# A change to a kernel

A Trainium2 kernel in Tile for eight cores. Each change is traced through the code before it is run; then its result is given, and at the end why.

## The inputs

From the reference program:

~~~python
kernel_name = 'mk_rec_standalone_d1_rec_cafcfc'
_drawn_inputs = setup_float32
def setup_float32(seed: int = 0):
    np.random.seed(seed)
    _w = jnp.asarray
    def _rec_inputs():
        import jax
        import jax.numpy as jnp
        _rk = jax.random.key(0)
        r_cin_inputs = 7.22013e-05 + 1.00017 * jax.random.normal(jax.random.fold_in(_rk, 1), (1024, 32, 64), jnp.float32)
        return r_cin_inputs
    r_cin_inputs = _rec_inputs()
    def _L0_rec_setup():
        import jax, jax.numpy as jnp
        import numpy as np
        FIELD = 32
        DIM = 64
        LAYER_SIZE = (128, 128)
        def _cin(x, weights, biases):
            B, F, D = x.shape
            hidden = x
            finals = []
            n_layers = len(weights)
            for i, (w, b) in enumerate(zip(weights, biases)):
                size = w.shape[0]
                z = jnp.einsum('bhd,bfd->bhfd', hidden, x).reshape(B, hidden.shape[1] * F, D)
                y = jnp.einsum('bcd,oc->bod', z, w) + b[None, :, None]
                y = jax.nn.relu(y)
                if i != n_layers - 1:
                    hidden, direct = (y[:, :size // 2, :], y[:, size // 2:, :])
                else:
                    direct = y
                finals.append(direct)
            return jnp.concatenate(finals, axis=1).sum(-1)
        key = jax.random.key(0)
        ks = jax.random.split(key, 5)
        B = 4096
        x = jax.random.normal(ks[0], (B, FIELD, DIM), dtype=jnp.float32)
        field_nums = [FIELD]
        params = {}
        for i, size in enumerate(LAYER_SIZE):
            in_ch = field_nums[-1] * field_nums[0]
            fan = 1.0 / np.sqrt(in_ch)
            params[f'w{i}'] = jax.random.uniform(ks[1 + 2 * i % 4], (size, in_ch), minval=-fan, maxval=fan, dtype=jnp.float32)
            params[f'b{i}'] = jax.random.uniform(ks[2 + 2 * i % 4], (size,), minval=-fan, maxval=fan, dtype=jnp.float32)
            field_nums.append(size // 2)
        return {'cin_inputs': x, 'w0': params['w0'], 'b0': params['b0'], 'w1': params['w1'], 'b1': params['b1']}
    _L0_rec_all = _L0_rec_setup()
    _L0_rec_in = {k: v for k, v in _L0_rec_all.items() if k in ('w0', 'b0', 'w1', 'b1', )}
    del _L0_rec_all
    return {
        "r_cin_inputs": r_cin_inputs,
        "L0_rec_w0": _L0_rec_in["w0"],
        "L0_rec_b0": _L0_rec_in["b0"],
        "L0_rec_w1": _L0_rec_in["w1"],
        "L0_rec_b1": _L0_rec_in["b1"],
    }
def setup_float32(seed=0):
    import zlib
    import numpy as np
    out = dict(_drawn_inputs(seed))
    spreads = {}
    factors = {}
    for name, (base, spread) in spreads.items():
        noise = np.random.default_rng([zlib.crc32(name.encode()), seed]).standard_normal(out[name].shape)
        drawn = base * np.exp(spread * noise) if base else spread * noise
        out[name] = jnp.asarray(drawn.astype(out[name].dtype))
    for name, factor in factors.items():
        out[name] = (out[name] * factor).astype(out[name].dtype)
    return out
def setup_inputs():
    return {k: jnp.asarray(v).astype(jnp.bfloat16) for k, v in setup_float32(0).items()}
~~~

## The kernel

This version passes the check below.

~~~python
import concourse.bass as bass
import concourse.tile as tile
from concourse import mybir
from concourse.masks import make_identity
ACT = mybir.ActivationFunctionType
ALU = mybir.AluOpType
BF = mybir.dt.bfloat16
F32 = mybir.dt.float32
F = 32
D = 64
BLK = 512
HALF = 64
UNITS = [[0], [1], [2, 3], [4, 5], [6, 7]]
def input_shard_spec():
    return {"r_cin_inputs": (("core_a", "core_b", "hbm"), None, None)}
def view(t, offset, dims):
    return bass.AP(t.tensor, t.offset + offset, dims)
def pitch(t):
    return t.ap[0][0]
def kernel(tc, ins, outs):
    nc = tc.nc
    x = ins["r_cin_inputs"]
    w0, b0 = ins["L0_rec_w0"], ins["L0_rec_b0"]
    w1, b1 = ins["L0_rec_w1"], ins["L0_rec_b1"]
    out = outs[0]
    with (
        nc.allow_low_precision(reason="the sum over d stays fp32 in the engine; its one store is the bf16 output"),
        tc.sbuf_pool(name="const", bufs=1) as cst,
        tc.sbuf_pool(name="xa", bufs=2) as xa,
        tc.sbuf_pool(name="z", bufs=3) as zp,
        tc.sbuf_pool(name="h", bufs=3) as hp,
        tc.psum_pool(name="ps1", bufs=2) as ps1,
        tc.psum_pool(name="ps2", bufs=2) as ps2,
        tc.psum_pool(name="pst", bufs=2) as pst,
        tc.tile_pool(name="dram", bufs=1, space=bass.MemoryType.DRAM) as dram,
    ):
        scratch = {}
        def spread(u, engines):
            n = len(UNITS[u])
            xd = dram.tile([2, F, 2, n * BLK], BF, name="xd%d" % u)
            eng = iter(engines)
            for c in range(2):
                for h in range(2):
                    r0 = HALF * h + 8 * UNITS[u][0]
                    next(eng).dma_start(
                        out=xd[c, :, h, :].rearrange("f (b d) -> f b d", d=D),
                        in_=x[r0:r0 + 8 * n].rearrange("b f d -> f b d"))
            scratch[u] = xd
        spread(0, (nc.sync, nc.sync, nc.scalar, nc.scalar))
        w0s = cst.tile([128, F, F], BF, name="w0s")
        nc.sync.dma_start(out=w0s[:].rearrange("o h f -> o (h f)"), in_=w0[:, :])
        w1s = cst.tile([128, 2, F, F], BF, name="w1s")
        nc.sync.dma_start(out=w1s[:].rearrange("o t h f -> o (t h f)"), in_=w1[:, :])
        ident = cst.tile([128, 128], BF, name="ident")
        make_identity(nc, ident[:])
        spread(1, (nc.gpsimd,) * 4)
        b0h = cst.tile([128, 1], BF, name="b0h")
        b0d = cst.tile([128, 1], BF, name="b0d")
        b1t = cst.tile([128, 1], BF, name="b1t")
        nc.gpsimd.dma_start(out=b0h[0:64, :], in_=b0[0:64].unsqueeze(1))
        nc.gpsimd.dma_start(out=b0h[64:128, :], in_=b0[0:64].unsqueeze(1))
        nc.gpsimd.dma_start(out=b0d[0:64, :], in_=b0[64:128].unsqueeze(1))
        nc.gpsimd.dma_start(out=b0d[64:128, :], in_=b0[64:128].unsqueeze(1))
        nc.gpsimd.dma_start(out=b1t[:, :], in_=b1[:].unsqueeze(1))
        for u in range(2, len(UNITS)):
            spread(u, (nc.gpsimd,) * 4)
        loads, squares = {}, {}
        def alloc_unit(u):
            n = len(UNITS[u])
            xd = scratch[u][:].rearrange("c f h n -> (c f) (h n)")
            A = xa.tile([128, 2, n * BLK], BF, name="A%d" % n)
            B = xa.tile([128, 8, 2, n * BLK], BF, name="B%d" % n)
            loads[u] = (xd, A, B)
        def load_A(u, eng):
            xd, A, B = loads[u]
            W = 2 * len(UNITS[u]) * BLK
            eng.dma_start(out=A[:].rearrange("p h n -> p (h n)"),
                          in_=view(xd, 0, [[pitch(xd), F], [0, 4], [1, W]]))
        def load_B(u, k, eng):
            xd, A, B = loads[u]
            W = 2 * len(UNITS[u]) * BLK
            row = pitch(xd)
            eng.dma_start(out=B[:, k].rearrange("p h n -> p (h n)"),
                          in_=view(xd, (4 * k + 1) * row, [[row, F], [row, 4], [1, W]]))
        def load_sq(u, eng):
            xd, A, B = loads[u]
            n = len(UNITS[u])
            XQ = xa.tile([128, BLK], BF, name="XQ")
            SQ = xa.tile([128, BLK], BF, name="SQ")
            g = 64 * n
            eng.dma_start(out=XQ[0:g, :],
                          in_=view(xd, 0, [[BLK, 2 * n], [pitch(xd), F], [1, BLK]]))
            nc.scalar.activation(SQ[0:g, :], XQ[0:g, :], ACT.Square)
            squares[u] = SQ
        alloc_unit(0)
        load_A(0, nc.sync)
        for k in range(4):
            load_B(0, k, nc.scalar if k % 2 == 0 else nc.sync)
        load_sq(0, nc.sync)
        w0e = zp.tile([128, F, 2 * F], BF, name="w0e", tag="z2", bufs=4)
        for half in range(2):
            nc.vector.tensor_add(
                out=w0e[:, :, F * half:F * half + F], in0=w0s[:],
                in1=w0s[:].rearrange("o h f -> o f h"))
        w0g = cst.tile([128, 5, F, 4], BF, name="w0g")
        we = w0e[:]
        pe = pitch(we)
        for k in range(4):
            nc.vector.tensor_copy(
                w0g[:, k], view(we, 4 * k + 1, [[pe, 128], [2 * F + 1, F], [1, 4]]))
        nc.vector.tensor_scalar_mul(w0g[:, 3, :, 3], w0g[:, 3, :, 3], 0.5)
        nc.vector.tensor_copy(
            w0g[:, 4].rearrange("o f q -> o (f q)").rearrange("o (q f) -> o q f", q=4),
            view(w0s[:], 0, [[pitch(w0s[:]), 128], [0, 4], [F + 1, F]]))
        w0T = cst.tile([128, 5, 128], BF, name="w0T")
        pt0 = pst.tile([128, 8, 128], BF, name="pt")
        for k in range(5):
            nc.tensor.transpose(pt0[:, k, :], w0g[:, k].rearrange("o f q -> o (f q)"), ident[:])
        nc.vector.tensor_copy(w0T[:], pt0[:, 0:5, :])
        w1e = zp.tile([128, 2, F, 2 * F], BF, name="w1e", tag="z2", bufs=4)
        w1g = zp.tile([128, 16, F, 4], BF, name="w1g", tag="z2", bufs=4)
        w1T = cst.tile([128, 16, 128], BF, name="w1T")
        def prep_w1():
            we1 = w1e[:]
            p1 = pitch(we1)
            for t in range(2):
                for half in range(2):
                    nc.gpsimd.tensor_copy(w1e[:, t, :, F * half:F * half + F], w1s[:, t])
                pt = pst.tile([128, 8, 128], BF, name="pt")
                for k in range(8):
                    nc.gpsimd.tensor_copy(
                        w1g[:, 8 * t + k],
                        view(we1, 2 * F * F * t + 4 * k + 1, [[p1, 128], [2 * F + 1, F], [1, 4]]))
                    nc.tensor.transpose(
                        pt[:, k, :], w1g[:, 8 * t + k].rearrange("o f q -> o (f q)"), ident[:])
                nc.scalar.activation(w1T[:, 8 * t:8 * t + 8, :], pt[:], ACT.Copy)
        res1 = cst.tile([128, HALF], BF, name="res1")
        res2 = cst.tile([128, 2, HALF], BF, name="res2")
        hid = {}
        def layer1(u, fine=False):
            xd, A, B = loads[u]
            SQ = squares[u]
            n = len(UNITS[u])
            psH, psD, zs = [], [], []
            for i in range(n):
                z = zp.tile([128, 4, 2, BLK], BF, name="z1", bufs=2)
                cols = slice(BLK * i, BLK * i + BLK)
                for k0, kn in ([(k, 1) for k in range(4)] if fine else [(0, 4)]):
                    nc.vector.tensor_tensor(
                        out=z[:, k0:k0 + kn],
                        in0=A[:, :, cols].unsqueeze(1).to_broadcast([128, kn, 2, BLK]),
                        in1=B[:, k0:k0 + kn, :, cols], op=ALU.mult)
                zs.append(z)
                psH.append(ps1.tile([128, BLK], F32, name="psH"))
                psD.append(ps1.tile([128, BLK], F32, name="psD"))
            for i in range(n):
                for k in range(4):
                    for half, pp in ((0, psH[i]), (1, psD[i])):
                        for h in range(2):
                            nc.tensor.matmul(
                                pp[64 * h:64 * h + 64, :],
                                lhsT=w0T[:, k, 64 * half:64 * half + 64],
                                rhs=zs[i][:, k, h, :], start=(k == 0), stop=False,
                                tile_position=(0, 64 * h))
            for half, ps in ((0, psH), (1, psD)):
                for q in range(2 * n):
                    h, i = divmod(q, n)
                    nc.tensor.matmul(
                        ps[i][64 * h:64 * h + 64, :],
                        lhsT=w0T[32 * q:32 * q + 32, 4, 64 * half:64 * half + 64],
                        rhs=SQ[32 * q:32 * q + 32, :], start=False, stop=True,
                        tile_position=(32 * q, 64 * h))
            for i in range(n):
                P = UNITS[u][i]
                Hs = hp.tile([128, BLK], BF, name="Hs")
                nc.scalar.activation(Hs[:], psH[i][:], ACT.Relu, bias=b0h[:])
                hv = Hs[:]
                ph = pitch(hv)
                H = hp.tile([128, 2, 2, BLK], BF, name="H", bufs=3)
                for h in range(2):
                    for t in range(2):
                        nc.sync.dma_start(
                            out=H[:, h, t, :],
                            in_=view(hv, (64 * h + 32 * t) * ph, [[ph, 32], [0, 4], [1, BLK]]))
                hid[P] = H
            for i in range(n):
                P = UNITS[u][i]
                junk = hp.tile([128, BLK], BF, name="junk")
                for j in range(8):
                    nc.scalar.activation(
                        junk[:, D * j:D * j + D], psD[i][:, D * j:D * j + D], ACT.Relu, bias=b0d[:],
                        accum_out=res1[:, 8 * P + j:8 * P + j + 1])
        def finish2(P, h, acc):
            junk = hp.tile([128, BLK], BF, name="junk2")
            for j in range(8):
                nc.scalar.activation(
                    junk[:, D * j:D * j + D], acc[:, D * j:D * j + D], ACT.Relu, bias=b1t[:],
                    accum_out=res2[:, h, 8 * P + j:8 * P + j + 1])
        def layer2(u, i, steps):
            xd, A, B = loads[u]
            P = UNITS[u][i]
            H = hid[P]
            cols = slice(BLK * i, BLK * i + BLK)
            acc, done = {}, {0: 0, 1: 0}
            for h, t, k0, kn in steps:
                if h not in acc:
                    acc[h] = ps2.tile([128, BLK], F32, name="acc")
                z = zp.tile([128, 8, BLK], BF, name="z2", tag="z2", bufs=4)
                nc.vector.tensor_tensor(
                    out=z[:, 0:kn],
                    in0=H[:, h, t, :].unsqueeze(1).to_broadcast([128, kn, BLK]),
                    in1=B[:, k0:k0 + kn, h, cols], op=ALU.mult)
                for k in range(kn):
                    nc.tensor.matmul(
                        acc[h][:], lhsT=w1T[:, 8 * t + k0 + k, :], rhs=z[:, k, :],
                        start=(done[h] == 0), stop=(done[h] == 15))
                    done[h] += 1
                if done[h] == 16:
                    finish2(P, h, acc[h])
        early = [(h, t, k0, 4) for k0 in (0, 4) for h in range(2) for t in range(2)]
        plain = [(h, t, 0, 8) for h in range(2) for t in range(2)]
        def load_rest(u, ks, eng=None):
            for k in ks:
                load_B(u, k, eng or nc.sync)
        alloc_unit(1)
        load_A(1, nc.sync)
        load_rest(1, range(4))
        load_sq(1, nc.sync)
        layer1(0, fine=True)
        prep_w1()
        load_rest(0, range(4, 8))
        layer1(1)
        load_rest(1, range(4, 8))
        def load_unit(u):
            alloc_unit(u)
            load_A(u, nc.sync)
            load_rest(u, range(8))
            load_sq(u, nc.sync)
        load_unit(2)
        layer2(0, 0, early)
        layer1(2)
        layer2(1, 0, plain)
        load_unit(3)
        layer2(2, 0, plain)
        layer1(3)
        layer2(2, 1, plain)
        load_unit(4)
        layer2(3, 0, plain)
        layer1(4)
        layer2(3, 1, plain)
        layer2(4, 0, plain)
        layer2(4, 1, plain)
        mine = cst.tile([128, 192], BF, name="mine")
        pt = pst.tile([128, 192], BF, name="pt")
        for h in range(2):
            nc.tensor.transpose(
                pt[64 * h:64 * h + 64, 0:64], res1[64 * h:64 * h + 64, :],
                ident[64 * h:64 * h + 64, 64 * h:64 * h + 64])
        nc.tensor.transpose(pt[:, 64:192], res2[:].rearrange("o h p -> o (h p)"), ident[:])
        nc.vector.tensor_copy(mine[:], pt[:])
        every = cst.tile([128, 8, 192], BF, name="every")
        with tc.collective(replica_groups=[list(range(8))], shared_outs=[every[:]], sems=1) as cc:
            (recv,) = cc.sems
            cc.remote_dma_broadcast_einops(every[:], mine[:], remote_sem=recv, repeat="R p f -> S p R f")
            cc.wait_inc(recv, 16, acquire=[every[:]])
        nc.sync.dma_start(out=out.rearrange("(r b) o -> b r o", r=8), in_=every[:])
~~~

## The check

Each version is built for the chip and then run in the instruction-level simulator with its race detector on. The run must end, and the outputs must be finite and agree with the reference within bounds. A version can fail by a data race, a semaphore race, a deadlock, NaN or inf, wrong values, a read of memory that it has not written, or a refusal by the build. The simulator fills memory that was never written with NaN and refuses most reads of bytes that still belong to an earlier tile. Tile gives a tile its slot at its first write; tiles of one tag take their slots in the order in which the code first writes them, while other ready work may be reordered; a deadlock over slots is found when the kernel is built.

## Change 1, to the kernel above

~~~diff
--- before.py
+++ after.py
@@ -4,19 +4,26 @@
 from concourse.masks import make_identity
 ACT = mybir.ActivationFunctionType
 ALU = mybir.AluOpType
+ENG = mybir.EngineType
 BF = mybir.dt.bfloat16
 F32 = mybir.dt.float32
 F = 32
 D = 64
 BLK = 512
 HALF = 64
-UNITS = [[0], [1], [2, 3], [4, 5], [6, 7]]
+NR = [4, 4, 8, 16, 16, 8, 8]
+R0 = [sum(NR[:u]) for u in range(len(NR))]
+LAST = len(NR) - 1
+NE = R0[LAST]
 def input_shard_spec():
     return {"r_cin_inputs": (("core_a", "core_b", "hbm"), None, None)}
 def view(t, offset, dims):
     return bass.AP(t.tensor, t.offset + offset, dims)
 def pitch(t):
     return t.ap[0][0]
+def pieces(u):
+    n = max(1, NR[u] // 8)
+    return n, NR[u] * D // n
 def kernel(tc, ins, outs):
     nc = tc.nc
     x = ins["r_cin_inputs"]
@@ -27,33 +34,193 @@
         nc.allow_low_precision(reason="the sum over d stays fp32 in the engine; its one store is the bf16 output"),
         tc.sbuf_pool(name="const", bufs=1) as cst,
         tc.sbuf_pool(name="xa", bufs=2) as xa,
-        tc.sbuf_pool(name="z", bufs=3) as zp,
-        tc.sbuf_pool(name="h", bufs=3) as hp,
+        tc.sbuf_pool(name="z", bufs=2) as zp,
+        tc.sbuf_pool(name="h", bufs=2) as hp,
         tc.psum_pool(name="ps1", bufs=2) as ps1,
         tc.psum_pool(name="ps2", bufs=2) as ps2,
         tc.psum_pool(name="pst", bufs=2) as pst,
         tc.tile_pool(name="dram", bufs=1, space=bass.MemoryType.DRAM) as dram,
+        tc.manual_schedule(engines={ENG.SP, ENG.PE, ENG.Activation, ENG.DVE, ENG.Pool}),
     ):
-        scratch = {}
+        scratch, loads, squares, hid = {}, {}, {}, {}
         def spread(u, engines):
-            n = len(UNITS[u])
-            xd = dram.tile([2, F, 2, n * BLK], BF, name="xd%d" % u)
+            n = NR[u]
+            xd = dram.tile([2, F, 2, n * D], BF, name="xd%d" % u)
             eng = iter(engines)
             for c in range(2):
                 for h in range(2):
-                    r0 = HALF * h + 8 * UNITS[u][0]
+                    r0 = HALF * h + R0[u]
                     next(eng).dma_start(
                         out=xd[c, :, h, :].rearrange("f (b d) -> f b d", d=D),
-                        in_=x[r0:r0 + 8 * n].rearrange("b f d -> f b d"))
+                        in_=x[r0:r0 + n].rearrange("b f d -> f b d"))
             scratch[u] = xd
-        spread(0, (nc.sync, nc.sync, nc.scalar, nc.scalar))
+        def alloc_unit(u):
+            W = NR[u] * D
+            xd = scratch[u][:].rearrange("c f h n -> (c f) (h n)")
+            A = xa.tile([128, 2, W], BF, name="A%d" % u, tag="A", bufs=3)
+            B = xa.tile([128, 8, 2, W], BF, name="B%d" % u, tag="B", bufs=3)
+            loads[u] = (xd, A, B)
+        def load_A(u, eng):
+            xd, A, B = loads[u]
+            eng.dma_start(out=A[:].rearrange("p h n -> p (h n)"),
+                          in_=view(xd, 0, [[pitch(xd), F], [0, 4], [1, 2 * NR[u] * D]]))
+        def load_B(u, ks, engines):
+            xd, A, B = loads[u]
+            row = pitch(xd)
+            for k, eng in zip(ks, engines):
+                eng.dma_start(
+                    out=B[:, k].rearrange("p h n -> p (h n)"),
+                    in_=view(xd, (4 * k + 1) * row, [[row, F], [row, 4], [1, 2 * NR[u] * D]]))
+        def load_sq(u, eng):
+            xd, A, B = loads[u]
+            n, w = pieces(u)
+            XQ = xa.tile([128, BLK], BF, name="XQ")
+            SQ = xa.tile([128, BLK], BF, name="SQ")
+            g = 64 * n
+            eng.dma_start(out=XQ[0:g, 0:w], in_=view(xd, 0, [[w, 2 * n], [pitch(xd), F], [1, w]]))
+            squares[u] = (XQ, SQ)
+        def load_unit(u, eng):
+            alloc_unit(u)
+            load_A(u, eng)
+            load_B(u, range(4), [eng] * 4)
+            load_sq(u, eng)
+            load_B(u, range(4, 8), [eng] * 4)
+        def layer1(u, heng, fine=False):
+            xd, A, B = loads[u]
+            XQ, SQ = squares[u]
+            n, w = pieces(u)
+            g = 64 * n
+            psH, psD, zs = [], [], []
+            for i in range(n):
+                z = zp.tile([128, 4, 2, w], BF, name="z1", tag="z1", bufs=2)
+                cols = slice(w * i, w * i + w)
+                for k0, kn in ([(k, 1) for k in range(4)] if fine else [(0, 4)]):
+                    nc.vector.tensor_tensor(
+                        out=z[:, k0:k0 + kn],
+                        in0=A[:, :, cols].unsqueeze(1).to_broadcast([128, kn, 2, w]),
+                        in1=B[:, k0:k0 + kn, :, cols], op=ALU.mult)
+                zs.append(z)
+                psH.append(ps1.tile([128, BLK], F32, name="psH"))
+                psD.append(ps1.tile([128, BLK], F32, name="psD"))
+            nc.scalar.activation(SQ[0:g, 0:w], XQ[0:g, 0:w], ACT.Square)
+            for i in range(n):
+                for k in range(4):
+                    for half, pp in ((0, psH[i]), (1, psD[i])):
+                        for h in range(2):
+                            nc.tensor.matmul(
+                                pp[64 * h:64 * h + 64, 0:w],
+                                lhsT=w0T[:, k, 64 * half:64 * half + 64],
+                                rhs=zs[i][:, k, h, :], start=(k == 0), stop=False,
+                                tile_position=(0, 64 * h))
+            for half, ps in ((0, psH), (1, psD)):
+                for q in range(2 * n):
+                    h, i = divmod(q, n)
+                    nc.tensor.matmul(
+                        ps[i][64 * h:64 * h + 64, 0:w],
+                        lhsT=w0T[32 * q:32 * q + 32, 4, 64 * half:64 * half + 64],
+                        rhs=SQ[32 * q:32 * q + 32, 0:w], start=False, stop=True,
+                        tile_position=(32 * q, 64 * h))
+            for i in range(n):
+                Hs = hp.tile([128, w], BF, name="Hs", tag="Hs", bufs=3)
+                nc.scalar.activation(Hs[:], psH[i][:, 0:w], ACT.Relu, bias=b0h[:])
+                hv = Hs[:]
+                ph = pitch(hv)
+                H = hp.tile([128, 2, 2, w], BF, name="H", tag="H", bufs=3)
+                for h in range(2):
+                    for t in range(2):
+                        heng.dma_start(
+                            out=H[:, h, t, :],
+                            in_=view(hv, (64 * h + 32 * t) * ph, [[ph, 32], [0, 4], [1, w]]))
+                hid[u, i] = H
+            rows = NR[u] // n
+            for i in range(n):
+                r, col = res1[u == LAST], R0[u] * (u != LAST) + rows * i
+                junk = hp.tile([128, BLK], BF, name="junk", bufs=1)
+                for j in range(rows):
+                    nc.scalar.activation(
+                        junk[:, D * j:D * j + D], psD[i][:, D * j:D * j + D], ACT.Relu, bias=b0d[:],
+                        accum_out=r[:, col + j:col + j + 1])
+        def finish2(u, i, h, acc, j0, rows):
+            n, w = pieces(u)
+            r, col = res2[u == LAST], R0[u] * (u != LAST) + (w // D) * i + j0
+            junk = hp.tile([128, BLK], BF, name="junk2", bufs=1)
+            for j in range(rows):
+                nc.scalar.activation(
+                    junk[:, D * j:D * j + D], acc[:, D * j:D * j + D], ACT.Relu, bias=b1t[:],
+                    accum_out=r[:, h, col + j:col + j + 1])
+        def products2(u, i, h, t, k0, kn):
+            xd, A, B = loads[u]
+            n, w = pieces(u)
+            z = zp.tile([128, kn, w], BF, name="z2", tag="z2", bufs=4)
+            nc.vector.tensor_tensor(
+                out=z[:],
+                in0=hid[u, i][:, h, t, :].unsqueeze(1).to_broadcast([128, kn, w]),
+                in1=B[:, k0:k0 + kn, h, w * i:w * i + w], op=ALU.mult)
+            return z
+        def layer2(u, i, h):
+            n, w = pieces(u)
+            acc = ps2.tile([128, BLK], F32, name="acc")
+            for t in range(2):
+                z = products2(u, i, h, t, 0, 8)
+                for k in range(8):
+                    nc.tensor.matmul(
+                        acc[:, 0:w], lhsT=w1T[:, 8 * t + k, :], rhs=z[:, k, :],
+                        start=(t == 0 and k == 0), stop=(t == 1 and k == 7))
+            finish2(u, i, h, acc, 0, w // D)
+        def layer2_early(u):
+            n, w = pieces(u)
+            acc = [ps2.tile([128, BLK], F32, name="acc") for h in range(2)]
+            for k0 in (0, 4):
+                for h in range(2):
+                    for t in range(2):
+                        z = products2(u, 0, h, t, k0, 4)
+                        for k in range(4):
+                            nc.tensor.matmul(
+                                acc[h][:, 0:w], lhsT=w1T[:, 8 * t + k0 + k, :], rhs=z[:, k, :],
+                                start=(t == 0 and k0 == 0 and k == 0),
+                                stop=(t == 1 and k0 == 4 and k == 3))
+            for h in range(2):
+                finish2(u, 0, h, acc[h], 0, w // D)
+        def layer2_last(u, i, h):
+            n, w = pieces(u)
+            z = [products2(u, i, h, t, 0, 8) for t in range(2)]
+            for part, tag in ((0, "psH"), (1, "psD")):
+                c = w // 2
+                acc = ps1.tile([128, BLK], F32, name=tag)
+                for t in range(2):
+                    for k in range(8):
+                        nc.tensor.matmul(
+                            acc[:, 0:c], lhsT=w1T[:, 8 * t + k, :],
+                            rhs=z[t][:, k, c * part:c * part + c],
+                            start=(t == 0 and k == 0), stop=(t == 1 and k == 7))
+                finish2(u, i, h, acc, c // D * part, c // D)
+        def gather(r1, r2, rows, r0, name):
+            pt = pst.tile([rows, 2, 192], BF, name="pt")
+            for h in range(2):
+                nc.tensor.transpose(
+                    pt[:, h, 0:64], r1[64 * h:64 * h + 64, :],
+                    ident[64 * h:64 * h + 64, 64 * h:64 * h + 64])
+                nc.tensor.transpose(pt[:, h, 64:192], r2[:, h, :], ident[:])
+            mine = cst.tile([rows, 2, 192], BF, name="mine" + name)
+            nc.vector.tensor_copy(mine[:], pt[:])
+            every = cst.tile([rows, 8, 2, 192], BF, name="every" + name)
+            with tc.collective(replica_groups=[list(range(8))], shared_outs=[every[:]], sems=1) as cc:
+                (recv,) = cc.sems
+                cc.remote_dma_broadcast_einops(
+                    every[:].rearrange("p r h o -> p r (h o)"), mine[:].rearrange("p h o -> p (h o)"),
+                    remote_sem=recv, repeat="R p f -> S p R f")
+                cc.wait_inc(recv, 16, acquire=[every[:]])
+            nc.sync.dma_start(
+                out=out.rearrange("(rh b) o -> b rh o", b=HALF)[r0:r0 + rows],
+                in_=every[:].rearrange("p r h o -> p (r h) o"))
+        spread(0, (nc.sync, nc.scalar, nc.sync, nc.scalar))
         w0s = cst.tile([128, F, F], BF, name="w0s")
         nc.sync.dma_start(out=w0s[:].rearrange("o h f -> o (h f)"), in_=w0[:, :])
-        w1s = cst.tile([128, 2, F, F], BF, name="w1s")
-        nc.sync.dma_start(out=w1s[:].rearrange("o t h f -> o (t h f)"), in_=w1[:, :])
+        w1s = cst.tile([128, 2 * F, F], BF, name="w1s")
+        nc.sync.dma_start(out=w1s[:].rearrange("o h f -> o (h f)"), in_=w1[:, :])
+        spread(1, (nc.gpsimd,) * 4)
         ident = cst.tile([128, 128], BF, name="ident")
         make_identity(nc, ident[:])
-        spread(1, (nc.gpsimd,) * 4)
         b0h = cst.tile([128, 1], BF, name="b0h")
         b0d = cst.tile([128, 1], BF, name="b0d")
         b1t = cst.tile([128, 1], BF, name="b1t")
@@ -62,205 +229,80 @@
         nc.gpsimd.dma_start(out=b0d[0:64, :], in_=b0[64:128].unsqueeze(1))
         nc.gpsimd.dma_start(out=b0d[64:128, :], in_=b0[64:128].unsqueeze(1))
         nc.gpsimd.dma_start(out=b1t[:, :], in_=b1[:].unsqueeze(1))
-        for u in range(2, len(UNITS)):
+        for u in range(2, len(NR)):
             spread(u, (nc.gpsimd,) * 4)
-        loads, squares = {}, {}
-        def alloc_unit(u):
-            n = len(UNITS[u])
-            xd = scratch[u][:].rearrange("c f h n -> (c f) (h n)")
-            A = xa.tile([128, 2, n * BLK], BF, name="A%d" % n)
-            B = xa.tile([128, 8, 2, n * BLK], BF, name="B%d" % n)
-            loads[u] = (xd, A, B)
-        def load_A(u, eng):
-            xd, A, B = loads[u]
-            W = 2 * len(UNITS[u]) * BLK
-            eng.dma_start(out=A[:].rearrange("p h n -> p (h n)"),
-                          in_=view(xd, 0, [[pitch(xd), F], [0, 4], [1, W]]))
-        def load_B(u, k, eng):
-            xd, A, B = loads[u]
-            W = 2 * len(UNITS[u]) * BLK
-            row = pitch(xd)
-            eng.dma_start(out=B[:, k].rearrange("p h n -> p (h n)"),
-                          in_=view(xd, (4 * k + 1) * row, [[row, F], [row, 4], [1, W]]))
-        def load_sq(u, eng):
-            xd, A, B = loads[u]
-            n = len(UNITS[u])
-            XQ = xa.tile([128, BLK], BF, name="XQ")
-            SQ = xa.tile([128, BLK], BF, name="SQ")
-            g = 64 * n
-            eng.dma_start(out=XQ[0:g, :],
-                          in_=view(xd, 0, [[BLK, 2 * n], [pitch(xd), F], [1, BLK]]))
-            nc.scalar.activation(SQ[0:g, :], XQ[0:g, :], ACT.Square)
-            squares[u] = SQ
         alloc_unit(0)
         load_A(0, nc.sync)
-        for k in range(4):
-            load_B(0, k, nc.scalar if k % 2 == 0 else nc.sync)
-        load_sq(0, nc.sync)
-        w0e = zp.tile([128, F, 2 * F], BF, name="w0e", tag="z2", bufs=4)
-        for half in range(2):
-            nc.vector.tensor_add(
-                out=w0e[:, :, F * half:F * half + F], in0=w0s[:],
-                in1=w0s[:].rearrange("o h f -> o f h"))
-        w0g = cst.tile([128, 5, F, 4], BF, name="w0g")
-        we = w0e[:]
-        pe = pitch(we)
-        for k in range(4):
-            nc.vector.tensor_copy(
-                w0g[:, k], view(we, 4 * k + 1, [[pe, 128], [2 * F + 1, F], [1, 4]]))
-        nc.vector.tensor_scalar_mul(w0g[:, 3, :, 3], w0g[:, 3, :, 3], 0.5)
-        nc.vector.tensor_copy(
-            w0g[:, 4].rearrange("o f q -> o (f q)").rearrange("o (q f) -> o q f", q=4),
-            view(w0s[:], 0, [[pitch(w0s[:]), 128], [0, 4], [F + 1, F]]))
+        load_B(0, range(4), (nc.scalar, nc.sync, nc.scalar, nc.sync))
+        load_sq(0, nc.scalar)
+        alloc_unit(1)
+        load_A(1, nc.sync)
+        load_B(1, range(4), (nc.sync,) * 4)
+        load_sq(1, nc.sync)
+        load_B(0, range(4, 8), (nc.sync,) * 4)
+        load_B(1, range(4, 8), (nc.sync,) * 4)
+        w0e = zp.tile([128, F, 48], BF, name="w0e", tag="z2", bufs=4)
+        w0f = w0s[:].rearrange("o h f -> o f h")
+        nc.vector.tensor_add(out=w0e[:, :, 0:32], in0=w0s[:], in1=w0f)
+        nc.vector.tensor_add(out=w0e[:, :, 32:48], in0=w0s[:, :, 0:16], in1=w0f[:, :, 0:16])
+        we, p0 = w0e[:], pitch(w0e[:])
+        twice = view(we, 16, [[p0, 128], [49, F]])
+        nc.vector.tensor_scalar_mul(twice, twice, 0.5)
+        w0g = cst.tile([128, 5, 128], BF, name="w0g")
+        nc.vector.tensor_copy(w0g[:, 0:4].rearrange("o k (f q) -> o k f q", q=4),
+                              view(we, 1, [[p0, 128], [4, 4], [49, F], [1, 4]]))
+        nc.vector.tensor_copy(w0g[:, 4].rearrange("o (q f) -> o q f", q=4),
+                              view(w0s[:], 0, [[pitch(w0s[:]), 128], [0, 4], [F + 1, F]]))
         w0T = cst.tile([128, 5, 128], BF, name="w0T")
         pt0 = pst.tile([128, 8, 128], BF, name="pt")
         for k in range(5):
-            nc.tensor.transpose(pt0[:, k, :], w0g[:, k].rearrange("o f q -> o (f q)"), ident[:])
-        nc.vector.tensor_copy(w0T[:], pt0[:, 0:5, :])
-        w1e = zp.tile([128, 2, F, 2 * F], BF, name="w1e", tag="z2", bufs=4)
-        w1g = zp.tile([128, 16, F, 4], BF, name="w1g", tag="z2", bufs=4)
+            nc.tensor.transpose(pt0[:, k, :], w0g[:, k], ident[:])
+        nc.scalar.activation(w0T[:], pt0[:, 0:5, :], ACT.Copy)
+        w1e = zp.tile([128, 2 * F, 2, F], BF, name="w1e", tag="z2", bufs=4)
+        nc.vector.tensor_copy(w1e[:], w1s[:].unsqueeze(2).to_broadcast([128, 2 * F, 2, F]))
+        w1g = zp.tile([128, 16, 128], BF, name="w1g", tag="z2", bufs=4)
         w1T = cst.tile([128, 16, 128], BF, name="w1T")
+        for t in range(2):
+            nc.vector.tensor_copy(
+                w1g[:, 8 * t:8 * t + 8].rearrange("o k (f q) -> o k f q", q=4),
+                view(w1e[:], 2 * F * F * t + 1, [[pitch(w1e[:]), 128], [4, 8], [2 * F + 1, F], [1, 4]]))
         def prep_w1():
-            we1 = w1e[:]
-            p1 = pitch(we1)
             for t in range(2):
-                for half in range(2):
-                    nc.gpsimd.tensor_copy(w1e[:, t, :, F * half:F * half + F], w1s[:, t])
                 pt = pst.tile([128, 8, 128], BF, name="pt")
                 for k in range(8):
-                    nc.gpsimd.tensor_copy(
-                        w1g[:, 8 * t + k],
-                        view(we1, 2 * F * F * t + 4 * k + 1, [[p1, 128], [2 * F + 1, F], [1, 4]]))
-                    nc.tensor.transpose(
-                        pt[:, k, :], w1g[:, 8 * t + k].rearrange("o f q -> o (f q)"), ident[:])
+                    nc.tensor.transpose(pt[:, k, :], w1g[:, 8 * t + k], ident[:])
                 nc.scalar.activation(w1T[:, 8 * t:8 * t + 8, :], pt[:], ACT.Copy)
-        res1 = cst.tile([128, HALF], BF, name="res1")
-        res2 = cst.tile([128, 2, HALF], BF, name="res2")
-        hid = {}
-        def layer1(u, fine=False):
-            xd, A, B = loads[u]
-            SQ = squares[u]
-            n = len(UNITS[u])
-            psH, psD, zs = [], [], []
-            for i in range(n):
-                z = zp.tile([128, 4, 2, BLK], BF, name="z1", bufs=2)
-                cols = slice(BLK * i, BLK * i + BLK)
-                for k0, kn in ([(k, 1) for k in range(4)] if fine else [(0, 4)]):
-                    nc.vector.tensor_tensor(
-                        out=z[:, k0:k0 + kn],
-                        in0=A[:, :, cols].unsqueeze(1).to_broadcast([128, kn, 2, BLK]),
-                        in1=B[:, k0:k0 + kn, :, cols], op=ALU.mult)
-                zs.append(z)
-                psH.append(ps1.tile([128, BLK], F32, name="psH"))
-                psD.append(ps1.tile([128, BLK], F32, name="psD"))
-            for i in range(n):
-                for k in range(4):
-                    for half, pp in ((0, psH[i]), (1, psD[i])):
-                        for h in range(2):
-                            nc.tensor.matmul(
-                                pp[64 * h:64 * h + 64, :],
-                                lhsT=w0T[:, k, 64 * half:64 * half + 64],
-                                rhs=zs[i][:, k, h, :], start=(k == 0), stop=False,
-                                tile_position=(0, 64 * h))
-            for half, ps in ((0, psH), (1, psD)):
-                for q in range(2 * n):
-                    h, i = divmod(q, n)
-                    nc.tensor.matmul(
-                        ps[i][64 * h:64 * h + 64, :],
-                        lhsT=w0T[32 * q:32 * q + 32, 4, 64 * half:64 * half + 64],
-                        rhs=SQ[32 * q:32 * q + 32, :], start=False, stop=True,
-                        tile_position=(32 * q, 64 * h))
-            for i in range(n):
-                P = UNITS[u][i]
-                Hs = hp.tile([128, BLK], BF, name="Hs")
-                nc.scalar.activation(Hs[:], psH[i][:], ACT.Relu, bias=b0h[:])
-                hv = Hs[:]
-                ph = pitch(hv)
-                H = hp.tile([128, 2, 2, BLK], BF, name="H", bufs=3)
-                for h in range(2):
-                    for t in range(2):
-                        nc.sync.dma_start(
-                            out=H[:, h, t, :],
-                            in_=view(hv, (64 * h + 32 * t) * ph, [[ph, 32], [0, 4], [1, BLK]]))
-                hid[P] = H
-            for i in range(n):
-                P = UNITS[u][i]
-                junk = hp.tile([128, BLK], BF, name="junk")
-                for j in range(8):
-                    nc.scalar.activation(
-                        junk[:, D * j:D * j + D], psD[i][:, D * j:D * j + D], ACT.Relu, bias=b0d[:],
-                        accum_out=res1[:, 8 * P + j:8 * P + j + 1])
-        def finish2(P, h, acc):
-            junk = hp.tile([128, BLK], BF, name="junk2")
-            for j in range(8):
-                nc.scalar.activation(
-                    junk[:, D * j:D * j + D], acc[:, D * j:D * j + D], ACT.Relu, bias=b1t[:],
-                    accum_out=res2[:, h, 8 * P + j:8 * P + j + 1])
-        def layer2(u, i, steps):
-            xd, A, B = loads[u]
-            P = UNITS[u][i]
-            H = hid[P]
-            cols = slice(BLK * i, BLK * i + BLK)
-            acc, done = {}, {0: 0, 1: 0}
-            for h, t, k0, kn in steps:
-                if h not in acc:
-                    acc[h] = ps2.tile([128, BLK], F32, name="acc")
-                z = zp.tile([128, 8, BLK], BF, name="z2", tag="z2", bufs=4)
-                nc.vector.tensor_tensor(
-                    out=z[:, 0:kn],
-                    in0=H[:, h, t, :].unsqueeze(1).to_broadcast([128, kn, BLK]),
-                    in1=B[:, k0:k0 + kn, h, cols], op=ALU.mult)
-                for k in range(kn):
-                    nc.tensor.matmul(
-                        acc[h][:], lhsT=w1T[:, 8 * t + k0 + k, :], rhs=z[:, k, :],
-                        start=(done[h] == 0), stop=(done[h] == 15))
-                    done[h] += 1
-                if done[h] == 16:
-                    finish2(P, h, acc[h])
-        early = [(h, t, k0, 4) for k0 in (0, 4) for h in range(2) for t in range(2)]
-        plain = [(h, t, 0, 8) for h in range(2) for t in range(2)]
-        def load_rest(u, ks, eng=None):
-            for k in ks:
-                load_B(u, k, eng or nc.sync)
-        alloc_unit(1)
-        load_A(1, nc.sync)
-        load_rest(1, range(4))
-        load_sq(1, nc.sync)
-        layer1(0, fine=True)
+        res1 = [cst.tile([128, NE], BF, name="res1e"), cst.tile([128, HALF - NE], BF, name="res1l")]
+        res2 = [cst.tile([128, 2, NE], BF, name="res2e"), cst.tile([128, 2, HALF - NE], BF, name="res2l")]
+        layer1(0, nc.scalar, fine=True)
         prep_w1()
-        load_rest(0, range(4, 8))
-        layer1(1)
-        load_rest(1, range(4, 8))
-        def load_unit(u):
-            alloc_unit(u)
-            load_A(u, nc.sync)
-            load_rest(u, range(8))
-            load_sq(u, nc.sync)
-        load_unit(2)
-        layer2(0, 0, early)
-        layer1(2)
-        layer2(1, 0, plain)
-        load_unit(3)
-        layer2(2, 0, plain)
-        layer1(3)
-        layer2(2, 1, plain)
-        load_unit(4)
-        layer2(3, 0, plain)
-        layer1(4)
-        layer2(3, 1, plain)
-        layer2(4, 0, plain)
-        layer2(4, 1, plain)
-        mine = cst.tile([128, 192], BF, name="mine")
-        pt = pst.tile([128, 192], BF, name="pt")
-        for h in range(2):
-            nc.tensor.transpose(
-                pt[64 * h:64 * h + 64, 0:64], res1[64 * h:64 * h + 64, :],
-                ident[64 * h:64 * h + 64, 64 * h:64 * h + 64])
-        nc.tensor.transpose(pt[:, 64:192], res2[:].rearrange("o h p -> o (h p)"), ident[:])
-        nc.vector.tensor_copy(mine[:], pt[:])
-        every = cst.tile([128, 8, 192], BF, name="every")
-        with tc.collective(replica_groups=[list(range(8))], shared_outs=[every[:]], sems=1) as cc:
-            (recv,) = cc.sems
-            cc.remote_dma_broadcast_einops(every[:], mine[:], remote_sem=recv, repeat="R p f -> S p R f")
-            cc.wait_inc(recv, 16, acquire=[every[:]])
-        nc.sync.dma_start(out=out.rearrange("(r b) o -> b r o", r=8), in_=every[:])
+        layer1(1, nc.scalar)
+        load_unit(2, nc.sync)
+        load_unit(3, nc.sync)
+        layer2_early(0)
+        layer2(1, 0, 0)
+        layer1(2, nc.gpsimd)
+        load_unit(4, nc.sync)
+        layer2(1, 0, 1)
+        layer2(2, 0, 0)
+        layer1(3, nc.gpsimd)
+        load_unit(5, nc.sync)
+        layer2(2, 0, 1)
+        layer2(3, 0, 0)
+        layer2(3, 0, 1)
+        layer1(4, nc.gpsimd)
+        load_unit(6, nc.sync)
+        layer2(3, 1, 0)
+        layer2(3, 1, 1)
+        layer2(4, 0, 0)
+        layer1(5, nc.gpsimd)
+        layer2(4, 0, 1)
+        layer2(4, 1, 0)
+        layer1(6, nc.gpsimd)
+        layer2(4, 1, 1)
+        layer2(5, 0, 0)
+        layer2(5, 0, 1)
+        layer2(6, 0, 0)
+        gather(res1[0], res2[0], NE, 0, "e")
+        layer2_last(6, 0, 1)
+        gather(res1[1], res2[1], HALF - NE, NE, "l")
~~~

### Trace

1. Hunks in order.
   - Constants: `UNITS` becomes `NR=[4,4,8,16,16,8,8]`, so R0=[0,4,8,16,32,48,56], LAST=6, NE=56. `pieces` gives n,w = 1,256; 1,256; 1,512; 2,512; 2,512; 1,512; 1,512.
   - Pools: z and h drop to 2, with explicit tags. `tc.manual_schedule` covers five engines.
   - Tags A and B get 3 slots. Square moves into `layer1`. H DMAs go to scalar (units 0 and 1) or gpsimd.
   - Layer 2 splits into `layer2`, `layer2_early` and `layer2_last`, the last using tags psH and psD.
   - `gather` runs twice, for 56 rows and then 8. res1 and res2 become early and late tiles.
   - w0e is 48 wide; the w1 weight copies move to DVE; the order of calls changes.

2. Scratch and loads. In `spread`, r0 = 64h+R0[u] with NR[u] rows; R0[6]+8 = 64, so each half is covered. The highest B read is k=7: row 29+31+3 = 63 of 64. Square view: `[[w, 2 * n], [pitch(xd), F], [1, w]]`. A scratch row is 2·n·w elements, so group q starts at w·q, and q = h·n+i matches `divmod(q, n)`. With n=1, partitions 64–127 of XQ and SQ stay unwritten, and every access stops at g=64 or 32q+32 ≤ 64. No unwritten read.

3. w0 weights. w0e[a,b] holds w[a,b]+w[b,a], columns 32–47 repeating 0–15. Read index: 1+49f+4k+q, which is row f, column f+4k+q+1; the maximum is 31+16=47. `twice` starts at 16 with step 49, so it is column f+16, the distance-16 pair that occurs twice. The old code halved `w0g[:, 3, :, 3]`, the same distance. Halving happens in place with identical input and output elements, before the copy. Values equal the old ones.

4. w1 weights. w1e is [64, 2, 32], a row of 64. For t the start is 2048t+1 and the h step is 65; column h+4k+q+1 reaches 31+28+3+1=63. Both repeats are written by one broadcast copy. Same matrix as the old gpsimd path. DVE may do these copies, SBUF to SBUF.

5. Tag z2, 4 slots: w0e, w1e, w1g, then products. `layer2_early` writes eight: the first takes the fourth slot, the next three follow w0e, w1e, w1g. w1g's last readers are the PE transposes of `prep_w1`, earlier on PE than any z2 matmul. Later products wait for matmuls that need only earlier products. `layer2_last` holds two at once, within four. No cycle.

6. Tag B, 3 slots. Do sync's early loads close a cycle? Units 0, 1, 2 fill it. `load_unit(3, nc.sync)` needs B0's slot, last read by `layer2_early(0)`, which is later in the text. Sync stops there. `layer2_early(0)` needs H0 (scalar DMA), w1T and B0 k=4–7, whose sync DMA stands before `load_unit(2)`. So DVE goes on, PE drains, and B0 frees. Next, B4 needs `layer2(1, 0, 1)`; DVE first runs `layer1(2)`, whose B2 was issued before the blocked load. B5 needs `layer2(2, 0, 1)`, behind `layer1(3)` with B3 already issued; B6 needs `layer2(3, 1, 1)`, behind `layer1(4)` with B4 issued. H for units 2–6 is on gpsimd, not behind the blocked sync queue. Per engine order there is no cycle. How `manual_schedule` walks the queues is not printed; strict textual allocation across all engines would refuse this.

7. XQ, 2 slots: XQ2 needs the Square of unit 0, XQ3 that of unit 1, XQ4 that of unit 2, each earlier in the text. A needs only `layer1` of three units before, also earlier.

8. H, 3 slots, in order (0),(1),(2),(3,0),(3,1),(4,0),(4,1),(5),(6).
   - (3,0) and (3,1) reuse 0 and 1, both finished before `layer1(3)`.
   - (4,0) reuses 2, finished by `layer2(2, 0, 1)`; (4,1) reuses (3,0), also finished.
   - (5) reuses (3,1), finished; (6) reuses (4,0), finished by `layer2(4, 0, 1)`.
   Every release precedes in the text.

9. Scalar queue. H DMAs for units 0 and 1 wait for Hs, produced just before them. Square of unit u needs an earlier load and, from unit 2 on, the SQ slot of unit u-2, whose matmuls in `layer1` are also earlier in the text. `finish2` needs PE matmuls that follow older work. Nothing waits backwards.

10. PSUM: psH 2, psD 2, acc 2, pt 2, eight banks. `layer2_early` keeps one acc per h in separate banks; start is at (t=0,k0=0,k=0) and stop at (t=1,k0=4,k=3), 16 matmuls each. `layer2_last` writes columns 0–255 and `finish2` reads four 64-column pieces from 0, into res2 columns 0–3 then 4–7. Its psH and psD predecessors are drained by scalar in `layer1(6)`.

11. Sum columns: units 0–5 fill 0–55, each with both h, before `gather(res1[0], ...)`; unit 6 fills 0–7 of the late tiles. `res1[u == LAST]` indexes by 0 or 1.

12. Gather transposes. Input partitions 64h..64h+63, output now at partition 0 for both h. For h=1 this is row 64, column 0, legal as K=64, M=56 or 8. Do two row tiles collide in one bank? The Trainium skill says TensorE writes from different row tiles into one bank and quadrant at once collide. Between the h=0 and h=1 res1 transposes stands `nc.tensor.transpose(pt[:, h, 64:192], r2[:, h, :], ident[:])`, which uses all 128 rows and therefore shares rows with each neighbour. MATMULs start and finish in program order, and these occupy common rows. The two half-height tiles are not adjacent. Element counts 64 and 128 are even and starts 4-byte aligned, so bf16 transposes land in place.

13. Output: `(rh b) o` with b=64 gives row 128r+64h+b, where mine is [b, h, o]. Rows 0–55 and 56–63 per half are disjoint stores.

14. Collectives. Each has its own `every`, a bufs=1 const tile, and its own `sems=1`. All cores run e then l. The transfer has 56 or 8 partitions instead of 128; `wait_inc(recv, 16, ...)` is unchanged. The helper's increments are not printed. For local DMAs the Trainium skill states a full 16 is posted whatever the engine count.

15. Space per partition, bytes. xa: 12288+98304+4096=114688. z: 16384+32768=49152. h: 3072+12288+2048=17408. const: 2048+4096+256+96+1280+1280+4096+416+1536+12288=27392. Total 208640 against about 208 KiB; about 4,200 left. It fits.

16. Weighing. No printed line gives a wrong value, an unwritten read or a cycle. The riskiest new access is B3's load ahead of B0's release; it is closed by B0's k=4–7 loads being issued before `load_unit(2, nc.sync)` and unit 0's H going through `nc.scalar`. Second is the h=1 transpose to partition 0, separated by the full-height transpose. Residual doubt lies in unprinted scheduling and collective behaviour. A pass is forecast.

Verdict before the run: it passes the check (chance of passing: 75 in 100).

### Result

The version failed with a data race.

~~~text
concourse.bass_interp.WorkerRaceCondition: Worker process crashed during simulation: 1 (exit code 1), 2 (exit code 1), 3 (exit code 1), 4 (exit code 1), 5 (exit code 1), 6 (exit code 1), 7 (exit code 1), 8 (exit code 1)
Worker 1 raised bass_rust.PsumBankConflict: PSUM bank conflict (core 0): PE WRITE(pt_1178) and the earlier PE WRITE(pt_1178) both use PSUM bank 7, partitions 0-31, and nothing orders them: the earlier instruction is PE instruction #948 and engine PE is only synchronized with PE instructions through #882. PSUM collision: two Tensor Engine matmuls from different row tiles (stationary operands at SBUF partitions 0 and 64, tiling mode 64x64) write the same PSUM bank quadrant (partitions 0-55 and 0-55) without ordering. The PE array runs different row tiles of one tiling mode concurrently; on trn2  [cut]
Prior Instruction I-1179 :  PE Matmult out=[dt.bfloat16@pt_1178_set:[[384, 56], [1, 64]]] in=[dt.bfloat16@ident_133_set:[[128, 64], [1, 64]], dt.bfloat16@res1e_220_set:[[56, 64], [1, 56]]] start_tensor_calc=True stop_tensor_calc=True is_transpose=True tile_size=(64, 64) tile_position=(0, 0) ldweights=False  layer=timed_kernel
Current Instruction I-1181 :  PE Matmult out=[dt.bfloat16@pt_1178_set+192:[[384, 56], [1, 64]]] in=[dt.bfloat16@ident_133_set+8256:[[128, 64], [1, 64]], dt.bfloat16@res1e_220_set+3584:[[56, 64], [1, 56]]] start_tensor_calc=True stop_tensor_calc=True is_transpose=True tile_size=(64, 64) tile_position=(64, 0) ldweights=False  layer=timed_kernel
Prior Instruction Traceback:
File "kernel.py", line 306, in kernel
gather(res1[0], res2[0], NE, 0, "e")
File "kernel.py", line 200, in gather
nc.tensor.transpose(
~~~

## Trying a fix

The message names two TensorE writes to `pt_1178` in PSUM bank 7: I-1179 from SBUF partitions 0-63 and I-1181 from 64-127, both 64x64 tiles, both writing partitions 0-55. `gather` sets this off with `pt[:, h, 0:64]`: both halves of `r1` now land at partition 0, at byte offsets 0 and 384 of one bank, where the old kernel wrote partitions 64h onward. Step 12 trusted the `r2` transpose between them, but to this checker queue order does not order two row tiles of one tiling mode. The second gather has the same slip. A repair needs one row tile, separate banks or an ordering wait. One full-height transpose of `r1[:]` cures both calls: its output columns 64h to 64h+63 are exactly half h, so no half-height tile remains. The message is cut after "on trn2".

~~~diff
--- before.py
+++ after.py
@@ -196,12 +196,14 @@
                 finish2(u, i, h, acc, c // D * part, c // D)
         def gather(r1, r2, rows, r0, name):
-            pt = pst.tile([rows, 2, 192], BF, name="pt")
+            pt = pst.tile([rows, 384], BF, name="pt")
+            nc.tensor.transpose(pt[:, 0:128], r1[:], ident[:])
             for h in range(2):
                 nc.tensor.transpose(
-                    pt[:, h, 0:64], r1[64 * h:64 * h + 64, :],
-                    ident[64 * h:64 * h + 64, 64 * h:64 * h + 64])
-                nc.tensor.transpose(pt[:, h, 64:192], r2[:, h, :], ident[:])
+                    pt[:, 128 + 128 * h:256 + 128 * h], r2[:, h, :], ident[:])
             mine = cst.tile([rows, 2, 192], BF, name="mine" + name)
-            nc.vector.tensor_copy(mine[:], pt[:])
+            nc.vector.tensor_copy(
+                mine[:, :, 0:64], pt[:, 0:128].rearrange("p (h o) -> p h o", h=2))
+            nc.vector.tensor_copy(
+                mine[:, :, 64:192], pt[:, 128:384].rearrange("p (h o) -> p h o", h=2))
             every = cst.tile([rows, 8, 2, 192], BF, name="every" + name)
             with tc.collective(replica_groups=[list(range(8))], shared_outs=[every[:]], sems=1) as cc:
~~~

All three transposes of each gather use the full 128 rows, so no two row tiles meet in a bank. The tile is still 768 bytes in one bank, and SBUF use is unchanged. Two copies cover 64 and 128 of the 192 columns of each half, leaving `mine` in its old layout. The remaining risk is a fault hidden behind this one, in `layer2_last` or in the two collectives, which the first run may not have reached. Chance of passing: 82 in 100.

The patched version passed the check.

The run confirms that the check passes, including both collectives and the two stores; it was not run on a chip. The patch cures the fault in both gathers: each has three full-height transposes, and no row tiles are left to order. It adds one evacuation copy per gather, two where one stood, and gives up no part of the change. "A repair needs one row tile, separate banks or an ordering wait" is too narrow: separate quadrants, as before the change, also serve.

## Why change 1 failed

The rule that decides the case is that two TensorE writes from different row tiles of one tiling mode may not meet in one PSUM bank and quadrant unless something orders them. It comes from the Trainium skill's PSUM page, which reports the collision on trn2. Tile adds nothing beyond queue order between two TensorE accesses to a bank within one tile, as here in `pt`.

Before the change `pt[64 * h:64 * h + 64, 0:64]` protected these lines: same bank, but disjoint quadrants.

Whether the full-height transpose in between would keep the two writes apart on a chip was not run.

The trace in hindsight. Step 12 went wrong. It asked the right question and closed it with an inference: that a transpose over all 128 rows must separate its neighbours. The statement that matmuls start and finish in program order was used against a narrower warning, that software must synchronize different row tiles on one bank; no semaphore or wait stands between the two.

Issue adjacency was never the stated condition. Bank, quadrant and row tile were, for writes that can run at the same time, and the removed line of the diff showed that the quadrants had been separate.

Step 16 ranked this place second and still forecast a pass. The space sum of 208640 bytes in step 15 stands on recount. Step 10 is loose in its last line: with two slots handed out in turn, the psH and psD tiles of `layer2_last` follow those of unit 5, drained in `layer1(5)`; both drains are earlier, so nothing turns on it. The cycle checks of steps 5 to 9 hold, and the patched version, which leaves those lines alone, built and ran to the end.

To carry over. When a change moves TensorE outputs that used to sit on separate partitions, list for each pair the row tile (start partition of the stationary operand), bank and quadrant; different row tiles of one tiling mode on one bank and quadrant need a real ordering, and the full-height transpose in between was not one to this checker.
